# A change to a kernel

A Trainium2 kernel in raw Bass. Each change is traced through the code before it is run; then its result is given, and at the end why.

## The inputs

From the reference program:

~~~python
kernel_name = 'mk_adj_ffn_d1_adj_256_9159a9'
~~~

The reference program's inputs, by name, type and shape:

~~~text
x: float32 [8, 2048, 256]
adj: int32 [2048, 2048]
L0_gnn_W: float32 [256, 256]
L0_gnn_a: float32 [512, 1]
L0_ffn_router_w1: float32 [256, 128]
L0_ffn_router_b1: float32 [128]
L0_ffn_router_w2: float32 [128, 6]
L0_ffn_router_b2: float32 [6]
L0_ffn_expert_w1: float32 [6, 256, 256]
L0_ffn_expert_b1: float32 [6, 256]
L0_ffn_expert_w2: float32 [6, 256, 256]
L0_ffn_expert_b2: float32 [6, 256]
L0_ffn_expert_w3: float32 [6, 256, 256]
L0_ffn_expert_b3: float32 [6, 256]
~~~

## The kernel

This version passes the check below. Parts that the changes do not touch are left out, as marked.

~~~python
from contextlib import ExitStack
import numpy as np
import concourse.bass as bass
from concourse import mybir
ALU = mybir.AluOpType
ACT = mybir.ActivationFunctionType
AX = mybir.AxisListType
RMAX = bass.bass_isa.ReduceOp.max
F32 = mybir.dt.float32
F32R = mybir.dt.float32r
BF16 = mybir.dt.bfloat16
U8 = mybir.dt.uint8
I32 = mybir.dt.int32
U32 = mybir.dt.uint32
P = 128
BATCH, NODES, FEAT = 8, 2048, 256
TOKENS = BATCH * NODES
KF = FEAT // P
TILES = TOKENS // P
BT = NODES // P
GT = 2
GROUPS = TILES // GT
BG = BT // GT
GW = GT * P
EXPERTS, LAYERS, RH = 6, 3, 128
# ... lines 26 to 36 stand in the diff
OUT_ROWS = TOKENS + CHUNK
CH = 4
NC = BT // CH
SLOTS = 2 * BT - CH
AHEAD = BG - 1
CENTER = 60.0
SLOPE = 0.2
EPS = 1e-5
SW = 2 * FEAT + 2
def at_least(eng, sem, value):
    if not (isinstance(value, int) and value <= 0):
        eng.wait_ge(sem, value)
def waits_apart(eng, passed, *waits):
    for sem, v in waits:
        at_least(eng, sem, v)
    eng.sem_inc(passed, 1)
def project_stage(nc, t, A):
    with ExitStack() as ctx:
        def sb(name, shape, dt):
            return ctx.enter_context(nc.sbuf_tensor(name, shape, dt))
        def sem(name):
            return ctx.enter_context(nc.semaphore(name))
# ... lines 59 to 77 left out
        raw = sb("adj_raw", [P, 2, NODES], I32)
# ... lines 79 to 90 left out
        ps_T = ctx.enter_context(nc.psum_tensor("ps_T", [P, 2, KF, GW], F32))
        ps_h = ctx.enter_context(nc.psum_tensor("ps_h", [P, 2, GT, 512], F32))
        ps_deg = ctx.enter_context(nc.psum_tensor("ps_deg", [P, BT, 2], F32))
        ps_misc = ctx.enter_context(nc.psum_tensor("ps_misc", [P, 512], F32))
# ... lines 95 to 101 left out
        whi_ready = sem("whi_ready")
        wlo_ready = sem("wlo_ready")
# ... lines 104 to 111 left out
        xhi_ready = sem("xhi_ready")
        xlo_ready = sem("xlo_ready")
# ... lines 114 to 138 left out
        def _(sp):
# ... lines 140 to 142 left out
            def batch(b):
                for u in range(BG):
# ... lines 145 to 147 left out
                    if u % 4 == 0:
                        k = b * 2 + u // 4
                        at_least(sp, adj_halves, (k - 1) * 2)
                        sp.dma_start(raw[:, u // 4, :], A["adjT"][k]).then_inc(adj_in[u // 4], 16)
# ... lines 152 to 158 left out
        def _(pool):
            pool.memset(t.ident[:, :], 0.0).then_inc(ident_zero, 1)
# ... lines 161 to 165 left out
            def batch(b):
                for s in range(2):
                    k = b * 2 + s
                    waits_apart(pool, adj_passed, (adj_in[s], (b + 1) * 16), (deg_counted, k - 1))
                    pool.tensor_scalar(adj_bf[:, s, :], raw[:, s, :], 0.0, None, ALU.is_gt).then_inc(adj_halves, 1)
# ... lines 171 to 176 left out
        def _(pe):
            def transposes(n, s):
                at_least(pe, xlo_ready, n - 1)
                pe.wait_ge(xn_ready, (n + 1) * GT)
                for k in range(KF):
                    for u in range(GT):
                        last = pe.transpose(ps_T[:, s, k, u * P:(u + 1) * P], xn[:, s, u, k * P:(k + 1) * P],
                                            t.ident[:, :])
                last.then_inc(transposed, 1)
            def project(n, s):
                at_least(pe, scores_copied, n - 1)
                pe.wait_ge(xlo_ready, n + 1)
                for u in range(GT):
                    for i, (l, r) in enumerate([(xT_hi, w_hi), (xT_hi, w_lo), (xT_lo, w_hi)]):
                        for k in range(KF):
                            last = pe.matmul(ps_h[:, s, u, 0:FEAT + 2], l[:, s, k, u * P:(u + 1) * P], r[:, k, :],
                                             start=(i == 0 and k == 0), stop=(i == 2 and k == KF - 1))
                last.then_inc(h_ready, 1)
            def count(b, s):
                k = b * 2 + s
                pe.wait_ge(adj_halves, 2 * k + 1)
                for i in range(BT):
                    last = pe.matmul(ps_deg[:, i, :], adj_bf[:, s, i * P:(i + 1) * P], ones[:, :],
                                     start=(isinstance(b, int) and s == 0 and i == 0), stop=True,
                                     skip_group_check=True)
                last.then_inc(deg_counted, 1)
# ... lines 203 to 212 left out
            pe.wait_ge(wlo_ready, 1)
# ... lines 214 to 216 left out
            for k in range(KF):
                last = pe.matmul(ps_misc[0:BATCH, 0:FEAT], bsum[:, k, :], w[:, k, 0:FEAT],
                                 start=(k == 0), stop=(k == KF - 1))
            last.then_inc(hsum_ready, 1)
            pe.wait_ge(s1_ready, 1)
            pe.wait_ge(hmean_ready, 1)
            pe.transpose(ps_misc[:, 0:TILES], s1[:, :], t.ident[:, :]).then_inc(s1T_ready, 1)
        @block.scalar
        def _(act):
            act.wait_ge(consts, 2)
            def rows(n, s):
                act.wait_ge(meanvar_ready, (n + 1) * GT)
                act.activation(std[:, s, :], meanvar[:, s, :, 1], ACT.Sqrt, bias=eps[:, 0:1]).then_inc(std_ready, 1)
            def split(n, s):
                act.wait_ge(transposed, n + 1)
                at_least(act, h_ready, n - 1)
                for k in range(KF):
                    last = act.activation(xT_hi[:, s, k, :], ps_T[:, s, k, :], ACT.Copy,
                                          accum_out=xsum[:, n, k:k + 1])
                last.then_inc(xhi_ready, 1)
            def save(n, s, n2):
                act.wait_ge(h_ready, n + 1)
                at_least(act, h_saved[s], n2 * 16)
                act.activation(hsb[:, s, :, :], ps_h[:, s, :, 0:FEAT], ACT.Copy).then_inc(h_copied, 1)
# ... lines 241 to 257 left out
            act.activation(t.col_neg[:, :], rel[:, :], ACT.Exp, scale=SLOPE).then_inc(exps_ready, 1)
# ... lines 259 to 265 left out
        def _(dve):
            dve.wait_ge(weights_in, 32)
            for s in range(2):
                for k in range(KF):
                    last = dve.tensor_tensor_reduce(junk[:, s, k, :], w[:, k, 0:FEAT], arow[:, s, :], 1.0, 0.0, ALU.mult,
# ... lines 271 to 276 left out
            def moments(n, s, n2):
# ... lines 278 to 280 left out
                waits_apart(dve, stats_passed, (stats_ready, (n + 1) * GT))
                for u in range(GT):
                    dve.bn_aggr(meanvar[:, s, u, :], stats[:, s, u, :]).then_inc(meanvar_ready, 1)
            def normalise(n, s):
# ... lines 285 to 288 left out
                for u in range(GT):
                    dve.tensor_scalar(xn[:, s, u, :], xin[:, s, u, :], meanvar[:, s, u, 0:1], rstd[:, s, u:u + 1],
                                      ALU.subtract, ALU.mult).then_inc(xn_ready, 1)
            def split(n, s):
                dve.wait_ge(xhi_ready, n + 1)
                at_least(dve, h_ready, n - 1)
                dve.tensor_tensor(xT_lo[:, s, :, :], ps_T[:, s, :, :], xT_hi[:, s, :, :].bitcast(F32), ALU.subtract
                                  ).then_inc(xlo_ready, 1)
# ... lines 297 to 308 left out
            dve.wait_ge(xhi_ready, GROUPS)
# ... lines 310 to 315 left out
            dve.tensor_scalar(t.neg_s2[:, :], s2, -1.0, None, ALU.mult).then_inc(tail, 1)
            dve.wait_ge(deg_counted, BT)
            dve.tensor_scalar(t.alone[:, :], ps_deg[:, :, 0], 0.0, None, ALU.is_equal).then_inc(tail, 1)
            dve.wait_ge(hsum_ready, 1)
            dve.tensor_scalar(hmean[:, :], ps_misc[0:BATCH, 0:FEAT], 1.0 / NODES, None, ALU.mult).then_inc(hmean_ready, 1)
# ... lines 321 to 326 left out
            dve.tensor_tensor(of_batch(rel), s2.rearrange("p (b t) -> p b t", b=BATCH), peak, ALU.subtract).then_inc(tail, 1)
            dve.tensor_tensor(of_batch(q), score[:, :, 0].rearrange("p (b t) -> p b t", b=BATCH), peak, ALU.add).then_inc(tail, 1)
            dve.wait_ge(tail, 4)
            dve.tensor_scalar(relc[:, :], rel[:, :], CENTER, None, ALU.add).then_inc(exp_in, 1)
            dve.tensor_scalar(qs[:, :], q[:, :], SLOPE, None, ALU.mult).then_inc(tail, 1)
            dve.tensor_scalar(qc[:, :], q[:, :], -CENTER, None, ALU.add).then_inc(tail, 1)
# ... lines 333 to 335 left out
            dve.tensor_tensor(qs[:, :], qs[:, :], top[:, :], ALU.subtract).then_inc(tail, 1)
            dve.wait_ge(tail, 8)
            dve.tensor_tensor(qc[:, :], qc[:, :], top[:, :], ALU.subtract).then_inc(exp_in, 1)
# ... lines 339 to 342 left out
            for i, col in enumerate((t.col_pos, t.col_neg)):
                dve.tensor_tensor(t.col_parts[:, :, i, 1], col[:, :], t.col_parts[:, :, i, 0].bitcast(F32),
                                  ALU.subtract).then_inc(tail, 1)
def attend_stage(nc, t, A):
    with ExitStack() as ctx:
        def sb(name, shape, dt):
            return ctx.enter_context(nc.sbuf_tensor(name, shape, dt))
        def sem(name):
            return ctx.enter_context(nc.semaphore(name))
        def psum(name, shape):
            return ctx.enter_context(nc.psum_tensor(name, shape, F32))
# ... lines 354 to 358 left out
        hin = sb("hin", [P, GT, FEAT], F32)
# ... lines 360 to 452 left out
        zero_saved = sem("zero_saved")
# ... lines 454 to 457 left out
        def pipeline(eng, body, start=0):
# ... lines 459 to 472 left out
        def half(n, s):
            return (n - s) // 2 if isinstance(n, int) else (n - s) // 2
        @block.sync
        def _(sp):
# ... lines 477 to 481 left out
            def load_h(m):
                at_least(sp, lo_ready, m * 2 * GT)
                sp.dma_start(hin[:, :, :], A["h"][m]).then_inc(h_in, 16)
            load_h(0)
            with sp.Fori(1, AHEAD) as m:
                load_h(m)
            def body(n, s, ahead):
                if runs(n):
                    at_least(sp, mp_ready, (n - 1) * BT)
                    sp.dma_start(s1row[:, s, :], A["s1_rows"][n].to_broadcast([P, GW])).then_inc(s1_in[s], 16)
                    if not isinstance(n, int) or n >= 2:
# ... lines 493 to 500 left out
                if runs(n):
                    if not isinstance(n, int) or n >= 2:
                        sp.wait_ge(x1_saved[s], half(n, s) * 16)
                        sp.wait_ge(xn_ready, (n - 1) * GT)
                    sp.dma_start(xres[:, s, :, :], A["x"][n]).then_inc(xr_in[s], 16)
            pipeline(sp, body)
            for s in range(2):
                sp.wait_ge(x1_saved[s], GROUPS // 2 * 16)
# ... lines 509 to 517 stand in the diff
            pool.memset(ones[:, :], 1.0).then_inc(const_zero, 1)
            pool.memset(logits[:, :, :], -3.0e38).then_inc(const_zero, 1)
            pool.iota(iota_e[:, :], [[1, EXPERTS]], base=0, channel_multiplier=0,
                      allow_small_or_imprecise_dtypes=True).then_inc(const_zero, 1)
            pool.iota(rank[:, 1, 1, 1, :], [[STRIDE, EXPERTS]], base=0, channel_multiplier=0,
                      allow_small_or_imprecise_dtypes=True).then_inc(const_zero, 1)
            pool.iota(xrow[:, 1, :, C_TOKEN], [[P, GT]], base=-GW, channel_multiplier=1,
# ... lines 525 to 528 left out
            def body(n, s, ahead):
                if runs(n):
                    for c in range(NC):
                        r = slice(c * CH, (c + 1) * CH)
                        pool.wait_ge(adj_ready, n * NC + c + 1)
                        pool.wait_ge(mp_ready, n * BT + (c + 1) * CH)
                        pool.tensor_tensor(mask_neg[:, r, :], mask_neg[:, r, :].bitcast(F32),
                                           mask_pos[:, r, :].bitcast(F32), ALU.subtract).then_inc(mm_ready, 1)
                if runs(n, 3):
                    m = n - 3
                    o = 1 - s
                    waits_apart(pool, pos_passed, (pos_ready, m + 1))
                    for u in range(GT):
                        for k in range(TOPK):
                            pool.indirect_dma_start(
                                A["lists"], bass.IndirectOffsetOnAxis(ap=pos[:, o, u, k:k + 1].bitcast(U32), axis=0),
                                xrow[:, o, u, :], None, bounds_check=LIST_ROWS - 1).then_inc(scattered[o], 16)
            pipeline(pool, body)
            for s in range(2):
                pool.wait_ge(scattered[s], GROUPS // 2 * 16 * GT * TOPK)
        @block.tensor
        def _(pe):
            def attend(n, c):
# ... lines 552 to 558 left out
                for u in range(GT):
                    if c == 0:
                        at_least(pe, att_ready, (n - 1) * GT + u + 1)
                    for j in range(c * CH, (c + 1) * CH):
                        slot = (n // BG * BT + c * CH) % SLOTS + j % CH
                        for i, (mask, acc) in enumerate(((mask_pos, u_pos[u]), (mask_neg, u_neg[u]))):
                            st = mask[:, j, u * P:(u + 1) * P]
                            pe.matmul(acc[:, 0:FEAT + 2], st, scaled[:, slot, i, 0:FEAT + 2], start=(j == 0), stop=False,
                                      skip_group_check=True)
                            last = pe.matmul(acc[:, 0:FEAT], st, scaled[:, slot, i, FEAT + 2:SW], start=False,
                                             stop=(j == BT - 1), skip_group_check=True)
                    if u == 1:
                        last.then_inc(masks_used, 1)
                    if u == 0 and c == NC - 1:
                        last.then_inc(u_ready, 1)
            def turn_rows(m, s):
                pe.wait_ge(xn_ready, (m + 1) * GT)
                at_least(pe, xT_copied, m)
                for k in range(KF):
                    for u in range(GT):
                        last = pe.transpose(ps_xT[:, k, u * P:(u + 1) * P], xrow[:, s, u, k * P:(k + 1) * P],
                                            t.ident[:, :])
                last.then_inc(xT_ready, 1)
            def router_hidden(m):
                pe.wait_ge(xT_copied, m + 1)
                at_least(pe, rh_copied, m)
                for k in range(KF):
                    last = pe.matmul(ps_rh[:, 0:GW], wr1[:, k, :], xT[:, k, :], start=(k == 0), stop=(k == KF - 1))
                last.then_inc(rh_ready, 1)
            def router_logits(m):
                pe.wait_ge(rh_copied, m + 1)
                at_least(pe, route, (m - 1) * STEPS + R_LOGITS)
                for u in range(GT):
                    last = pe.matmul(lg[:, u, 0:EXPERTS], rh[:, u * P:(u + 1) * P], wr2[:, :], start=(u == 0),
                                     stop=True, skip_group_check=True)
                last.then_inc(logits_ready, 1)
            def count_ranks(m):
                pe.wait_ge(sel_ready, m + 1)
                for i, w in enumerate((tri, ones)):
                    last = pe.matmul(ps_rk[:, i * GT * EXPERTS:(i + 1) * GT * EXPERTS], w[:, :],
                                     sel[:, :, :], start=(i == 0), stop=True, skip_group_check=True)
                last.then_inc(rank_ready, 1)
# ... lines 601 to 620 left out
        def _(act):
            act.wait_ge(const_zero, 6)
            act.wait_ge(small_in, 64)
            def scale(m):
                act.wait_ge(h_in, (m + 1) * 16)
                for u in range(GT):
                    slot = (m * GT + u) % SLOTS
                    for i, col in enumerate((t.col_pos, t.col_neg)):
                        act.activation(scaled[:, slot, i, 0:FEAT], hin[:, u, :], ACT.Copy,
                                       scale=col[:, bass.ds(m * GT + u, 1)]).then_inc(hi_ready, 1)
                act.activation(scaled[:, bass.ds(m * GT % SLOTS, GT), :, FEAT:FEAT + 2],
                               t.col_parts[:, bass.ds(m * GT, GT), :, :].bitcast(F32), ACT.Copy).then_inc(parts_ready, 1)
# ... lines 633 to 639 left out
            def body(n, s, ahead):
# ... lines 641 to 646 left out
                if runs(n, 1):
                    m = n - 1
                    for u in range(GT):
# ... lines 650 to 654 left out
                        act.activation(att[:, u, :], u_pos[u][:, 0:FEAT + 2], ACT.Copy,
                                       scale=t.row_pos[:, bass.ds(m * GT + u, 1)]).then_inc(v_ready, 1)
# ... lines 657 to 659 left out
                if runs(n, 2):
                    act.wait_ge(xT_ready, n - 2 + 1)
                    act.activation(xT[:, :, :], ps_xT[:, :, :], ACT.Copy).then_inc(xT_copied, 1)
# ... lines 663 to 675 left out
                if runs(n, 2):
                    act.wait_ge(rh_ready, n - 2 + 1)
                    act.activation(rh[:, :], ps_rh[:, 0:GW], ACT.Relu, bias=br1[:, 0:1]).then_inc(rh_copied, 1)
# ... lines 679 to 681 left out
                if runs(n, 1):
                    act.wait_ge(meanvar_ready, (m + 1) * GT)
                    act.activation(std[:, :], meanvar[:, :, 1], ACT.Sqrt, bias=eps[:, 0:1]).then_inc(std_ready, 1)
            pipeline(act, body)
        @block.vector
        def _(dve):
            def scale(m):
# ... lines 689 to 698 left out
            def masks_of(n, s):
                def mask(j):
                    if not runs(n):
                        return
                    if j == 0:
                        dve.wait_ge(s1_in[s], (half(n, s) + 1) * 16)
# ... lines 705 to 711 left out
            def take_out(m, s, u):
                dve.wait_ge(v_ready, m * GT + u + 1)
                dve.scalar_tensor_tensor(att[:, u, :], u_neg[u][:, 0:FEAT + 2], t.row_neg[:, bass.ds(m * GT + u, 1)],
                                         att[:, u, :], ALU.mult, ALU.add).then_inc(att_ready, 1)
            def finish_a(m, s, mask):
                tile = (m % BG) * GT
                dve.wait_ge(att_ready, (m + 1) * GT)
                dve.tensor_tensor(den[:, :], att[:, :, FEAT], att[:, :, FEAT + 1], ALU.add).then_inc(den_ready, 1)
                dve.wait_ge(hm_in[s], (half(m, s) + 1) * 16)
                for u in range(GT):
                    dve.scalar_tensor_tensor(att[:, u, 0:FEAT], hmean[:, s, :], t.alone[:, bass.ds(tile + u, 1)],
                                             att[:, u, 0:FEAT], ALU.mult, ALU.add).then_inc(mean_added, 1)
                dve.wait_ge(den_ready, m + 1)
                dve.tensor_tensor(den1[:, :], den[:, :], t.alone[:, bass.ds(tile, GT)], ALU.add).then_inc(den1_ready, 1)
# ... lines 726 to 733 left out
            def residual(m, s):
                dve.wait_ge(elu_ready, m + 1)
                dve.wait_ge(xr_in[s], (half(m, s) + 1) * 16)
                dve.scalar_tensor_tensor(xres[:, s, :, :], expo[:, :, :], -1.0, xres[:, s, :, :], ALU.add, ALU.add
                                         ).then_inc(x1_ready, 1)
            def moments(m, s):
# ... lines 740 to 742 left out
                waits_apart(dve, stats_passed, (stats_ready, (m + 1) * GT))
                for u in range(GT):
                    dve.bn_aggr(meanvar[:, u, :], stats[:, u, :]).then_inc(meanvar_ready, 1)
            def normalise(m, s, mask):
# ... lines 747 to 751 left out
                for u in range(GT):
                    dve.tensor_scalar(xrow[:, s, u, 0:FEAT], xres[:, s, u, :], meanvar[:, u, 0:1], rstd[:, u:u + 1],
                                      ALU.subtract, ALU.mult).then_inc(xn_ready, 1)
# ... lines 755 to 758 left out
            def choose(m, s, mask):
# ... lines 760 to 765 left out
                waits_apart(dve, route_passed, (route, m * STEPS + R_LOGITS))
# ... lines 767 to 769 left out
                waits_apart(dve, route_passed, (route, m * STEPS + R_BEST1))
# ... lines 771 to 786 left out
                dve.tensor_tensor(sel[:, :, :], chosen[:, :, 0, :], chosen[:, :, 1, :], ALU.add).then_inc(sel_ready, 1)
# ... lines 788 to 874 left out
            dve.memset(hin[:, :, :], 0.0).then_inc(zero_ready, 1)
            dve.wait_ge(route, GROUPS * STEPS)
            dve.tensor_copy(t.ends[:, :], rank[:, 1, 1, 1, :]).then_inc(counts_ready, 1)
def pad_stage(nc, t):
    with ExitStack() as ctx:
# ... lines 880 to 883 left out
        def _(pool):
            pool.memset(t.pad[:, :, :], 0.0).then_inc(pad_zero, 1)
            pool.wait_ge(pad_zero, 1)
            pool.iota(t.pad[:, :, C_TOKEN], [[1, CU]], base=TOKENS, channel_multiplier=CU,
                      allow_small_or_imprecise_dtypes=True).then_inc(pad_ready, 1)
            pool.wait_ge(pad_ready, 1)
def expert_stage(nc, t, A):
    with ExitStack() as ctx:
        def sb(name, shape, dt):
            return ctx.enter_context(nc.sbuf_tensor(name, shape, dt))
        def sem(name):
            return ctx.enter_context(nc.semaphore(name))
        def psum(name, shape):
            return ctx.enter_context(nc.psum_tensor(name, shape, F32))
# ... lines 898 to 917 stand in the diff
        counts = sb("counts", [P, EXPERTS], F32)
        more = sb("more", [P, EXPERTS, TOKENS // CHUNK], F32)
        chunks = sb("chunks", [P, EXPERTS], F32)
        upto = sb("upto", [P, EXPERTS], F32)
        passed = sb("passed", [P, CHUNKS, EXPERTS], F32)
        passed_n = sb("passed_n", [P, CHUNKS, EXPERTS], F32)
        owner = sb("owner", [P, CHUNKS], F32)
        before = sb("before", [P, CHUNKS], F32)
        offset = sb("offset", [P, CHUNKS], F32)
        base = sb("base", [P, CHUNKS], F32)
        owner5 = sb("owner5", [P, CHUNKS], F32)
# ... lines 929 to 940 stand in the diff
        plan_ready = sem("plan_ready")
        pads_saved = sem("pads_saved")
        rows_in = [sem(f"rows_in{i}") for i in range(2)]
        cur_ready = sem("cur_ready")
        bias_ready = sem("bias_ready")
        x_turned = sem("x_turned")
        xhi_ready = sem("xhi3_ready")
        xlo_ready = sem("xlo3_ready")
        z_ready = sem("z_ready")
        relu_ready = sem("relu_ready")
        ahi_ready = sem("ahi_ready")
        alo_ready = sem("alo_ready")
        first_ready = sem("first_ready")
        weight_ready = sem("weight_ready")
        token_ready = sem("token_ready")
        out_ready = sem("out_ready")
# ... lines 957 to 988 stand in the diff
                sp.dma_start(A["lists"][bass.ds(end, CHUNK), :].rearrange("(p u) f -> p u f", p=P), t.pad[:, :, :]
# ... lines 990 to 1002 stand in the diff
            pool.iota(iota_m[:, :], [[CHUNK, TOKENS // CHUNK]], base=0, channel_multiplier=0,
                      allow_small_or_imprecise_dtypes=True).then_inc(consts, 1)
            pool.iota(iota_c[:, :], [[1, CHUNKS]], base=0, channel_multiplier=0,
                      allow_small_or_imprecise_dtypes=True).then_inc(consts, 1)
# ... lines 1007 to 1095 stand in the diff
            def next_step(v, ins):
                ins.then_inc(plan, 1)
                dve.wait_ge(plan, v)
            dve.wait_ge(consts, 3)
            next_step(1, dve.tensor_tensor(counts[:, :], t.ends[:, :], starts[:, :], ALU.subtract))
            next_step(2, dve.tensor_tensor(
                more[:, :, :], counts[:, :].unsqueeze(2).to_broadcast([P, EXPERTS, TOKENS // CHUNK]),
                iota_m[:, :].unsqueeze(1).to_broadcast([P, EXPERTS, TOKENS // CHUNK]), ALU.is_gt))
            next_step(3, dve.tensor_reduce(chunks[:, :], more[:, :, :], AX.X, ALU.add))
            next_step(4, dve.tensor_copy(upto[:, 0:1], chunks[:, 0:1]))
            for e in range(1, EXPERTS):
                next_step(4 + e, dve.tensor_tensor(upto[:, e:e + 1], upto[:, e - 1:e], chunks[:, e:e + 1], ALU.add))
            wide = [P, CHUNKS, EXPERTS]
            next_step(10, dve.tensor_tensor(passed[:, :, :], iota_c[:, :].unsqueeze(2).to_broadcast(wide),
                                            upto[:, :].unsqueeze(1).to_broadcast(wide), ALU.is_ge))
            next_step(11, dve.tensor_tensor(passed_n[:, :, :], passed[:, :, :],
                                            chunks[:, :].unsqueeze(1).to_broadcast(wide), ALU.mult))
            next_step(12, dve.tensor_reduce(owner[:, :], passed[:, :, :], AX.X, ALU.add))
            next_step(13, dve.tensor_reduce(before[:, :], passed_n[:, :, :], AX.X, ALU.add))
            next_step(14, dve.tensor_tensor(offset[:, :], iota_c[:, :], before[:, :], ALU.subtract))
            next_step(15, dve.tensor_scalar(offset[:, :], offset[:, :], float(CHUNK), None, ALU.mult))
            next_step(16, dve.scalar_tensor_tensor(base[:, :], owner[:, :], float(STRIDE), offset[:, :], ALU.mult, ALU.add))
            next_step(17, dve.tensor_scalar(base[:, :], base[:, :], float(IDLE), None, ALU.min))
            next_step(18, dve.tensor_scalar(owner5[:, :], owner[:, :], float(EXPERTS - 1), None, ALU.min))
            next_step(19, dve.tensor_copy(base_i[:, :], base[:, :]))
            next_step(20, dve.tensor_copy(ends_i[:, :], t.ends[:, :]))
# ... lines 1122 to 1172 stand in the diff
def build(nc, A):
    with ExitStack() as ctx:
        def sb(name, shape, dt):
            return ctx.enter_context(nc.sbuf_tensor(name, shape, dt))
        k = Kept()
        k.ident = sb("ident", [P, P], F32)
        k.ends = sb("ends", [P, EXPERTS], F32)
# ... lines 1180 to 1192 left out
        k.pad = sb("pad", [P, CU, ROW], F32)
        pad_stage(nc, k)
        expert_stage(nc, k, A)
_INS = [("x", (TOKENS, FEAT), F32), ("adjT", (NODES, NODES), I32), ("L0_gnn_W", (FEAT, FEAT), F32),
# ... lines 1197 to 1200 left out
def kernel(**inputs):
# ... lines 1202 to 1208 left out
        args[name] = nc.dram_tensor(name, shape, dt, kind="ExternalInput").ap()
    out = nc.dram_tensor("out", (OUT_ROWS, FEAT), F32, kind="ExternalOutput").ap()
    tokens = "(n u p) f -> n p u f"
    A = {
        "x": args["x"].rearrange(tokens, u=GT, p=P),
        "adjT": args["adjT"].rearrange("(k p) i -> k p i", p=P),
        "W": args["L0_gnn_W"], "a": args["L0_gnn_a"], "out": out,
# ... lines 1216 to 1223 stand in the diff
        "b2": args["L0_ffn_expert_b2"], "b3": args["L0_ffn_expert_b3"],
        "lists": nc.dram_tensor("lists", (LIST_ROWS, ROW), F32, kind="Internal").ap(),
        "h": nc.dram_tensor("h", (GROUPS, P, GT, FEAT), F32, kind="Internal").ap(),
    }
    s1 = nc.dram_tensor("s1_rows", (TOKENS,), F32, kind="Internal").ap()
    A["s1_save"] = s1.rearrange("(t p) -> t p", p=P)
    A["s1_rows"] = s1.rearrange("(n one i) -> n one i", one=1, i=GW)
# ... lines 1231 to 1233 left out
    return r.results[0]["out"][:TOKENS].reshape(BATCH, NODES, FEAT)
~~~

## The check

Each version is built for the chip and then run in the instruction-level simulator with its race detector on. The run must end, and the outputs must be finite and agree with the reference within bounds. A version can fail by a data race, a semaphore race, a deadlock, NaN or inf, wrong values, a read of memory that it has not written, or a refusal by the build. The simulator fills memory that was never written with NaN and refuses most reads of bytes that still belong to an earlier tile.

## Change 1, to the kernel above

~~~diff
--- before.py
+++ after.py
@@ -26,11 +26,11 @@
 TOPK = 2
 ROW = FEAT + 4
 C_W2, C_DW, C_TOKEN, C_FIRST = range(FEAT, ROW)
-CHUNK = 1024
+CHUNK = 512
 CU = CHUNK // P
-HALF = 512
-HU = HALF // P
-CHUNKS = TOPK * TOKENS // CHUNK + EXPERTS - 1
+PAIR = 2
+TURNS = -(-(TOPK * TOKENS // CHUNK + EXPERTS - 1) // PAIR)
+CHUNKS = TURNS * PAIR
 STRIDE = TOKENS + CHUNK
 IDLE = EXPERTS * STRIDE
 LIST_ROWS = IDLE + CHUNK
@@ -509,9 +509,7 @@
             sp.wait_ge(zero_ready, 1)
             sp.dma_start(A["out_pad"], hin[:, :, :]).then_inc(zero_saved, 16)
             sp.dma_start(A["out_pad2"], hin[:, :, :]).then_inc(zero_saved, 16)
-            sp.dma_start(A["out_pad3"], hin[:, :, :]).then_inc(zero_saved, 16)
-            sp.dma_start(A["out_pad4"], hin[:, :, :]).then_inc(zero_saved, 16)
-            sp.wait_ge(zero_saved, 64)
+            sp.wait_ge(zero_saved, 32)
         @block.gpsimd
         def _(pool):
             pool.memset(eps[:, :], EPS).then_inc(const_zero, 1)
@@ -898,20 +896,20 @@
         M = FEAT // P
         all_hi = sb("all_hi", [P, EXPERTS, LAYERS, KF, FEAT], F32R)
         all_lo = sb("all_lo", [P, EXPERTS, LAYERS, KF, FEAT], F32R)
-        cur_hi = sb("cur_hi", [P, 2, LAYERS, KF, FEAT], F32R)
-        cur_lo = sb("cur_lo", [P, 2, LAYERS, KF, FEAT], F32R)
+        cur_hi = sb("cur_hi", [P, 2, PAIR, 2, KF, FEAT], F32R)
+        cur_lo = sb("cur_lo", [P, 2, PAIR, 2, KF, FEAT], F32R)
         bias_all = sb("bias_all", [P, 2, EXPERTS, M], F32)
-        bias = sb("bias", [P, 2, 2, M], F32)
+        bias = sb("bias", [P, 2, PAIR, 2, M], F32)
         b3 = sb("b3", [P, EXPERTS, FEAT], F32)
-        rows = sb("rows", [P, 2, CU, ROW], F32)
-        act_hi = [sb(f"act_hi{i}", [P, KF, HALF], F32R) for i in range(4)]
-        act_lo = [sb(f"act_lo{i}", [P, KF, HALF], F32R) for i in range(4)]
-        relu = sb("relu", [P, 2, HALF], F32)
-        y = sb("y", [P, 2, CU, FEAT], F32)
-        raw = [sb(f"w_raw{i}", [P, KF, FEAT], F32) for i in range(2)]
-        first = sb("first", [P, 2, CU], F32)
-        weight = sb("weight", [P, 2, CU], F32)
-        token = sb("token", [P, 2, CU], I32)
+        rows = sb("rows", [P, 2, PAIR, CU, ROW], F32)
+        x_hi, a1_hi, a2_hi = ([sb(f"{n}_hi{h}", [P, KF, CHUNK], F32R) for h in range(PAIR)] for n in ("x", "a1", "a2"))
+        x_lo, a1_lo, a2_lo = ([sb(f"{n}_lo{h}", [P, KF, CHUNK], F32R) for h in range(PAIR)] for n in ("x", "a1", "a2"))
+        relu = sb("relu", [P, 2, CHUNK], F32)
+        y = sb("y", [P, 2, PAIR, CU, FEAT], F32)
+        RAWS = 2 * PAIR * CU // KF
+        first = sb("first", [P, 2, PAIR, CU], F32)
+        weight = sb("weight", [P, 2, PAIR, CU], F32)
+        token = sb("token", [P, 2, PAIR, CU], I32)
         iota_m = sb("iota_m", [P, TOKENS // CHUNK], F32)
         iota_c = sb("iota_c", [P, CHUNKS], F32)
         starts = sb("starts", [P, EXPERTS], F32)
@@ -929,12 +927,12 @@
         base_i = sb("base_i", [P, CHUNKS], I32)
         owner_i = sb("owner_i", [P, CHUNKS], I32)
         ends_i = sb("ends_i", [P, EXPERTS], I32)
-        ps_x = [psum(f"ps_x{k}", [P, HALF]) for k in range(KF)]
-        ps_a = [[psum(f"ps_a{h}{m}", [P, HALF]) for m in range(M)] for h in range(2)]
-        ps_y = [psum(f"ps_y{i}", [P, 512]) for i in range(2)]
+        ps_x = [psum(f"ps_x{k}", [P, CHUNK]) for k in range(KF)]
+        ps_a = [[psum(f"ps_a{h}{m}", [P, CHUNK]) for m in range(M)] for h in range(PAIR)]
+        ps_y = [psum(f"ps_y{i}", [P, 2, FEAT]) for i in range(CU // 2)]
         consts = sem("consts3")
         biases_in = sem("biases_in")
-        raw_in = [sem(f"raw_in{i}") for i in range(2)]
+        raw_in = [sem(f"raw_in{i}") for i in range(RAWS)]
         whi_ready = sem("whi3_ready")
         wlo_ready = sem("wlo3_ready")
         plan = sem("plan")
@@ -957,32 +955,40 @@
         y_scaled = sem("y_scaled")
         y_ready = sem("y_ready")
         added = sem("added")
-        out_passed = sem("out_passed")
+        add_passed = sem("add_passed")
         load_passed = sem("load_passed")
-        ZC = 2 * 2 * M
+        ZC = 2 * PAIR * M
+        TU = PAIR * CU
         block = ctx.enter_context(nc.Block())
         def turns(eng, body):
             body(0, 0)
             body(1, 1)
-            with eng.Fori(1, CHUNKS // 2) as i:
+            with eng.Fori(1, (TURNS - 1) // 2) as i:
                 body(i * 2, 0)
                 body(i * 2 + 1, 1)
-            for c in range(CHUNKS // 2 * 2, CHUNKS):
+            for c in range((TURNS - 1) // 2 * 2, TURNS):
                 body(c, c % 2)
+        def follows(c):
+            return not isinstance(c, int) or c + 1 < TURNS
         def half(c, s):
             return (c - s) // 2
+        def raw(n):
+            r = n % RAWS
+            per = CU // KF
+            return y[:, r // (PAIR * per), r // per % PAIR, r % per * KF:(r % per + 1) * KF, :]
         @block.sync
         def _(sp):
+            def load_weights(n):
+                e, l = n // LAYERS, n % LAYERS
+                at_least(sp, wlo_ready, n - RAWS + 1)
+                sp.dma_start(raw(n), A["w"][l][e].rearrange("(k p) f -> p k f", p=P)).then_inc(raw_in[n % RAWS], 16)
+            for n in range(RAWS):
+                load_weights(n)
             with nc.allow_non_contiguous_dma(reason="biases, one number for each partition"):
                 sp.dma_start(bias_all[:, 0, :, :], A["b1"].rearrange("e (m p) -> p e m", p=P)).then_inc(biases_in, 16)
                 sp.dma_start(bias_all[:, 1, :, :], A["b2"].rearrange("e (m p) -> p e m", p=P)).then_inc(biases_in, 16)
             sp.dma_start(b3[:, :, :], A["b3"].rearrange("(one e) f -> one e f", one=1).to_broadcast([P, EXPERTS, FEAT])
                          ).then_inc(biases_in, 16)
-            for n in range(EXPERTS * LAYERS):
-                e, l = n // LAYERS, n % LAYERS
-                at_least(sp, wlo_ready, n - 1)
-                sp.dma_start(raw[n % 2][:, :, :], A["w"][l][e].rearrange("(k p) f -> p k f", p=P)
-                             ).then_inc(raw_in[n % 2], 16)
             sp.wait_ge(plan_ready, 1)
             for e in range(EXPERTS):
                 end = sp.value_load(ends_i[0:1, e:e + 1], min_val=e * STRIDE, max_val=e * STRIDE + TOKENS)
@@ -990,13 +996,18 @@
                              ).then_inc(pads_saved, 16)
             sp.dma_start(A["lists"][IDLE:LIST_ROWS, :].rearrange("(p u) f -> p u f", p=P), t.pad[:, :, :]
                          ).then_inc(pads_saved, 16)
+            for n in range(RAWS, EXPERTS * LAYERS):
+                load_weights(n)
             sp.wait_ge(pads_saved, 16 * (EXPERTS + 1))
             def turn(c, s):
-                start = sp.value_load(base_i[0:1, bass.ds(c, 1)], min_val=0, max_val=IDLE)
-                waits_apart(sp, load_passed, (token_ready, c - 1))
-                waits_apart(sp, load_passed, (x_turned, (c - 1) * 2))
-                sp.dma_start(rows[:, s, :, :], A["lists"][bass.ds(start, CHUNK), :].rearrange("(p u) f -> p u f", p=P)
-                             ).then_inc(rows_in[s], 16)
+                starts_at = [sp.value_load(base_i[0:1, bass.ds(c * PAIR + h, 1)], min_val=0, max_val=IDLE)
+                             for h in range(PAIR)]
+                waits_apart(sp, load_passed, (token_ready, (c - 1) * PAIR))
+                waits_apart(sp, load_passed, (x_turned, (c - 1) * PAIR))
+                for h in range(PAIR):
+                    sp.dma_start(rows[:, s, h, :, :],
+                                 A["lists"][bass.ds(starts_at[h], CHUNK), :].rearrange("(p u) f -> p u f", p=P)
+                                 ).then_inc(rows_in[s], 16)
             turns(sp, turn)
         @block.gpsimd
         def _(pool):
@@ -1007,89 +1018,107 @@
             pool.iota(starts[:, :], [[STRIDE, EXPERTS]], base=0, channel_multiplier=0,
                       allow_small_or_imprecise_dtypes=True).then_inc(consts, 1)
             def turn(c, s):
-                waits_apart(pool, out_passed, (token_ready, c + 1))
-                for u in range(CU):
-                    waits_apart(pool, out_passed, (y_ready, c * CU + u + 1), (added, c * CU * 16))
-                    pool.indirect_dma_start(A["out"], bass.IndirectOffsetOnAxis(ap=token[:, s, u:u + 1].bitcast(U32), axis=0),
-                                            y[:, s, u, :], None, bounds_check=OUT_ROWS - 1, compute_op=ALU.add
-                                            ).then_inc(added, 16)
+                for h in range(PAIR):
+                    waits_apart(pool, add_passed, (token_ready, c * PAIR + h + 1))
+                    for u in range(CU):
+                        waits_apart(pool, add_passed, (y_ready, c * TU + h * CU + u + 1),
+                                    (added, (c * PAIR + h) * CU * 16))
+                        pool.indirect_dma_start(
+                            A["out"], bass.IndirectOffsetOnAxis(ap=token[:, s, h, u:u + 1].bitcast(U32), axis=0),
+                            y[:, s, h, u, :], None, bounds_check=OUT_ROWS - 1, compute_op=ALU.add).then_inc(added, 16)
             turns(pool, turn)
             pool.wait_ge(added, CHUNKS * CU * 16)
         @block.tensor
         def _(pe):
-            def turn_x(c, s, h):
-                at_least(pe, xlo_ready, c * 2 + h)
+            def turn_rows(c, s, h):
+                at_least(pe, xlo_ready, c * PAIR + h)
                 if h == 0:
-                    pe.wait_ge(rows_in[s], (half(c, s) + 1) * 16)
+                    pe.wait_ge(rows_in[s], (half(c, s) + 1) * 16 * PAIR)
                 for k in range(KF):
-                    for u in range(HU):
-                        last = pe.transpose(ps_x[k][:, u * P:(u + 1) * P],
-                                            rows[:, s, h * HU + u, k * P:(k + 1) * P], t.ident[:, :])
+                    for u in range(CU):
+                        last = pe.transpose(ps_x[k][:, u * P:(u + 1) * P], rows[:, s, h, u, k * P:(k + 1) * P],
+                                            t.ident[:, :])
                 last.then_inc(x_turned, 1)
-            def product(out, pairs):
-                n = len(pairs)
-                for i, (l, r) in enumerate(pairs):
-                    last = pe.matmul(out, l, r, start=(i == 0), stop=(i == n - 1))
-                return last
             def layer(c, s, l, h):
                 if l == 0:
-                    pe.wait_ge(xlo_ready, c * 2 + h + 1)
-                    if h == 0:
-                        pe.wait_ge(cur_ready, (c + 1) * 2)
+                    a_hi, a_lo = x_hi[h], x_lo[h]
+                    pe.wait_ge(xlo_ready, c * PAIR + h + 1)
+                    pe.wait_ge(cur_ready, (c * PAIR + h + 1) * 2)
                 else:
+                    a_hi, a_lo = a1_hi[h], a1_lo[h]
                     pe.wait_ge(alo_ready, c * ZC + (h + 1) * M)
-                src = h + 2 * l
                 for m in range(M):
-                    at_least(pe, relu_ready, c * ZC + (l - 1) * 2 * M + h * M + m + 1)
-                    cols = slice(m * P, (m + 1) * P)
-                    product(ps_a[h][m][:, :],
-                            [(w[:, s, l, k, cols], a[src][:, k, :]) for w, a in
-                             ((cur_hi, act_hi), (cur_lo, act_hi), (cur_hi, act_lo)) for k in range(KF)]
-                            ).then_inc(z_ready, 1)
-            def last_layer(c, s, h):
-                pe.wait_ge(alo_ready, c * ZC + 2 * M + (h + 1) * M)
-                for u in range(HU):
-                    n = h * HU + u
-                    at_least(pe, y_scaled, c * CU + n - 1)
+                    at_least(pe, ahi_ready, c * ZC + (l - 1) * PAIR * M + h * M + m + 1)
+                    products = [(w[:, s, h, l, k, m * P:(m + 1) * P], a[:, k, :]) for w, a in
+                                ((cur_hi, a_hi), (cur_lo, a_hi), (cur_hi, a_lo)) for k in range(KF)]
+                    for i, (w, a) in enumerate(products):
+                        last = pe.matmul(ps_a[h][m][:, :], w, a, start=(i == 0), stop=(i == len(products) - 1))
+                    last.then_inc(z_ready, 1)
+            def last_layer(c, s, h, e):
+                pe.wait_ge(alo_ready, c * ZC + (PAIR + h + 1) * M)
+                for u in range(CU):
+                    n = c * TU + h * CU + u
+                    if u % 2 == 0:
+                        at_least(pe, y_scaled, n - CU + 2)
                     tok = slice(u * P, (u + 1) * P)
-                    product(ps_y[n % 2][:, 0:FEAT],
-                            [(a[h][:, k, tok], w[:, s, 2, k, :]) for a, w in
-                             ((act_hi, cur_hi), (act_hi, cur_lo), (act_lo, cur_hi)) for k in range(KF)]
-                            ).then_inc(out_ready, 1)
+                    products = [(a[h][:, k, tok], w[:, bass.ds(e, 1), 2, k, :].squeeze(1)) for a, w in
+                                ((a2_hi, all_hi), (a2_hi, all_lo), (a2_lo, all_hi)) for k in range(KF)]
+                    for i, (a, w) in enumerate(products):
+                        last = pe.matmul(ps_y[u // 2][:, u % 2, :], a, w, start=(i == 0 and u % 2 == 0),
+                                         stop=(i == len(products) - 1), skip_group_check=True)
+                    last.then_inc(out_ready, 1)
             def turn(c, s):
-                turn_x(c, s, 0)
-                turn_x(c, s, 1)
+                experts = [pe.value_load(owner_i[0:1, bass.ds(c * PAIR + h, 1)], min_val=0, max_val=EXPERTS - 1)
+                           for h in range(PAIR)]
                 for l in range(2):
-                    for h in range(2):
+                    for h in range(PAIR):
                         layer(c, s, l, h)
-                for h in range(2):
-                    last_layer(c, s, h)
+                for h in range(PAIR):
+                    if follows(c):
+                        turn_rows(c + 1, 1 - s, h)
+                    last_layer(c, s, h, experts[h])
+            pe.wait_ge(plan_ready, 1)
+            for h in range(PAIR):
+                turn_rows(0, 0, h)
             turns(pe, turn)
         @block.scalar
         def _(act):
-            act.wait_ge(biases_in, 48)
+            for n in range(EXPERTS * LAYERS):
+                e, l = n // LAYERS, n % LAYERS
+                act.wait_ge(raw_in[n % RAWS], (n // RAWS + 1) * 16)
+                act.activation(all_hi[:, e, l, :, :], raw(n), ACT.Copy).then_inc(whi_ready, 1)
+            def split_rows(c, h):
+                act.wait_ge(x_turned, c * PAIR + h + 1)
+                for k in range(KF):
+                    last = act.activation(x_hi[h][:, k, :], ps_x[k][:, :], ACT.Copy)
+                last.then_inc(xhi_ready, 1)
             def turn(c, s):
-                for h in range(2):
-                    act.wait_ge(x_turned, c * 2 + h + 1)
-                    at_least(act, out_ready, (c - 1) * CU + (h + 1) * HU)
-                    for k in range(KF):
-                        act.activation(act_hi[h][:, k, :], ps_x[k][:, :], ACT.Copy).then_inc(xhi_ready, 1)
-                act.wait_ge(bias_ready, c + 1)
-                for l in range(2):
-                    for h in range(2):
+                act.wait_ge(bias_ready, (c + 1) * PAIR)
+                for l, a_hi in enumerate((a1_hi, a2_hi)):
+                    for h in range(PAIR):
                         for m in range(M):
-                            i = l * 2 * M + h * M + m
+                            i = (l * PAIR + h) * M + m
                             act.wait_ge(z_ready, c * ZC + i + 1)
                             at_least(act, alo_ready, c * ZC + i - 1)
-                            act.activation(relu[:, m, :], ps_a[h][m][:, :], ACT.Relu, bias=bias[:, s, l, m:m + 1]
-                                           ).then_inc(relu_ready, 1)
-                act.wait_ge(weight_ready, c + 1)
-                for n in range(CU):
-                    act.wait_ge(out_ready, c * CU + n + 1)
-                    if n == 0:
-                        at_least(act, added, (c - 1) * CU * 16)
-                    act.activation(y[:, s, n, :], ps_y[n % 2][:, 0:FEAT], ACT.Copy, scale=weight[:, s, n:n + 1]
-                                   ).then_inc(y_scaled, 1)
+                            act.activation(relu[:, i % 2, :], ps_a[h][m][:, :], ACT.Relu,
+                                           bias=bias[:, s, h, l, m:m + 1]).then_inc(relu_ready, 1)
+                            act.activation(a_hi[h][:, m, :], ps_a[h][m][:, :], ACT.Relu,
+                                           bias=bias[:, s, h, l, m:m + 1]).then_inc(ahi_ready, 1)
+                for h in range(PAIR):
+                    if follows(c):
+                        split_rows(c + 1, h)
+                    act.wait_ge(weight_ready, c * PAIR + h + 1)
+                    for u in range(CU):
+                        n = c * TU + h * CU + u
+                        if u % 2 == 0:
+                            act.wait_ge(out_ready, n + 2)
+                        if h == 0 and u == 0:
+                            at_least(act, added, (c - 1) * TU * 16)
+                        act.activation(y[:, s, h, u, :], ps_y[u // 2][:, u % 2, :], ACT.Copy,
+                                       scale=weight[:, s, h, u:u + 1]).then_inc(y_scaled, 1)
+            for h in range(PAIR):
+                split_rows(0, h)
+            act.wait_ge(wlo_ready, EXPERTS * LAYERS)
             turns(act, turn)
         @block.vector
         def _(dve):
@@ -1122,51 +1151,69 @@
             dve.tensor_copy(owner_i[:, :], owner5[:, :]).then_inc(plan_ready, 1)
             for n in range(EXPERTS * LAYERS):
                 e, l = n // LAYERS, n % LAYERS
-                dve.wait_ge(raw_in[n % 2], (n // 2 + 1) * 16)
-                dve.tensor_copy(all_hi[:, e, l, :, :], raw[n % 2][:, :, :]).then_inc(whi_ready, 1)
                 dve.wait_ge(whi_ready, n + 1)
-                dve.tensor_tensor(all_lo[:, e, l, :, :], raw[n % 2][:, :, :], all_hi[:, e, l, :, :].bitcast(F32),
-                                  ALU.subtract).then_inc(wlo_ready, 1)
+                dve.tensor_tensor(all_lo[:, e, l, :, :], raw(n), all_hi[:, e, l, :, :].bitcast(F32), ALU.subtract
+                                  ).then_inc(wlo_ready, 1)
             dve.wait_ge(wlo_ready, EXPERTS * LAYERS)
             dve.wait_ge(biases_in, 48)
             dve.wait_ge(plan_ready, 1)
+            def take_expert(c, s):
+                experts = [dve.value_load(owner_i[0:1, bass.ds(c * PAIR + h, 1)], min_val=0, max_val=EXPERTS - 1)
+                           for h in range(PAIR)]
+                at_least(dve, z_ready, (c - 1) * ZC)
+                for h, e in enumerate(experts):
+                    for cur, whole in ((cur_hi, all_hi), (cur_lo, all_lo)):
+                        dve.tensor_copy(cur[:, s, h, :, :, :], whole[:, bass.ds(e, 1), 0:2, :, :].squeeze(1).bitcast(F32)
+                                        ).then_inc(cur_ready, 1)
+                at_least(dve, ahi_ready, (c - 1) * ZC)
+                for h, e in enumerate(experts):
+                    dve.tensor_copy(bias[:, s, h, :, :], bias_all[:, :, bass.ds(e, 1), :].squeeze(2)).then_inc(bias_ready, 1)
+            def take_weights(c, s):
+                dve.wait_ge(rows_in[s], (half(c, s) + 1) * 16 * PAIR)
+                for h in range(PAIR):
+                    q = c * PAIR + h
+                    dve.tensor_scalar(first[:, s, h, :], rows[:, s, h, :, C_FIRST], owner5[:, bass.ds(q, 1)], None,
+                                      ALU.is_equal).then_inc(first_ready, 1)
+                dve.wait_ge(first_ready, (2 * c + 1) * PAIR)
+                dve.tensor_tensor(first[:, s, :, :], first[:, s, :, :], rows[:, s, :, :, C_DW], ALU.mult
+                                  ).then_inc(first_ready, PAIR)
+                dve.wait_ge(first_ready, (2 * c + 2) * PAIR)
+                at_least(dve, y_scaled, (c - 1) * TU)
+                dve.tensor_tensor(weight[:, s, :, :], first[:, s, :, :], rows[:, s, :, :, C_W2], ALU.add
+                                  ).then_inc(weight_ready, PAIR)
+                at_least(dve, added, (c - 1) * TU * 16)
+                dve.tensor_copy(token[:, s, :, :], rows[:, s, :, :, C_TOKEN]).then_inc(token_ready, PAIR)
+            def split_rows(c, h):
+                dve.wait_ge(xhi_ready, c * PAIR + h + 1)
+                for k in range(KF):
+                    last = dve.tensor_tensor(x_lo[h][:, k, :], ps_x[k][:, :], x_hi[h][:, k, :].bitcast(F32), ALU.subtract)
+                last.then_inc(xlo_ready, 1)
             def turn(c, s):
-                e = dve.value_load(owner_i[0:1, bass.ds(c, 1)], min_val=0, max_val=EXPERTS - 1)
-                at_least(dve, out_ready, (c - 1) * CU)
-                dve.tensor_copy(cur_hi[:, s, :, :, :], all_hi[:, bass.ds(e, 1), :, :, :].squeeze(1).bitcast(F32)).then_inc(cur_ready, 1)
-                dve.tensor_copy(cur_lo[:, s, :, :, :], all_lo[:, bass.ds(e, 1), :, :, :].squeeze(1).bitcast(F32)).then_inc(cur_ready, 1)
-                at_least(dve, relu_ready, (c - 1) * ZC)
-                dve.tensor_copy(bias[:, s, :, :], bias_all[:, :, bass.ds(e, 1), :].squeeze(2)).then_inc(bias_ready, 1)
-                for h in range(2):
-                    for k in range(KF):
-                        dve.wait_ge(xhi_ready, (c * 2 + h) * KF + k + 1)
-                        last = dve.tensor_tensor(act_lo[h][:, k, :], ps_x[k][:, :], act_hi[h][:, k, :].bitcast(F32),
-                                                 ALU.subtract)
-                    last.then_inc(xlo_ready, 1)
-                dve.wait_ge(rows_in[s], (half(c, s) + 1) * 16)
-                dve.tensor_scalar(first[:, s, :], rows[:, s, :, C_FIRST], owner5[:, bass.ds(c, 1)], None, ALU.is_equal
-                                  ).then_inc(first_ready, 1)
-                dve.wait_ge(first_ready, 2 * c + 1)
-                dve.tensor_tensor(first[:, s, :], first[:, s, :], rows[:, s, :, C_DW], ALU.mult).then_inc(first_ready, 1)
-                dve.wait_ge(first_ready, 2 * c + 2)
-                at_least(dve, y_scaled, (c - 1) * CU)
-                dve.tensor_tensor(weight[:, s, :], first[:, s, :], rows[:, s, :, C_W2], ALU.add).then_inc(weight_ready, 1)
-                at_least(dve, added, (c - 1) * CU * 16)
-                dve.tensor_copy(token[:, s, :], rows[:, s, :, C_TOKEN]).then_inc(token_ready, 1)
-                for l in range(2):
-                    for h in range(2):
+                experts = [dve.value_load(owner_i[0:1, bass.ds(c * PAIR + h, 1)], min_val=0, max_val=EXPERTS - 1)
+                           for h in range(PAIR)]
+                if follows(c):
+                    take_expert(c + 1, 1 - s)
+                for l, (a_hi, a_lo) in enumerate(((a1_hi, a1_lo), (a2_hi, a2_lo))):
+                    for h in range(PAIR):
                         for m in range(M):
-                            i = l * 2 * M + h * M + m
-                            dst = h + 2 * (1 - l)
-                            dve.wait_ge(relu_ready, c * ZC + i + 1)
-                            dve.tensor_copy(act_hi[dst][:, m, :], relu[:, m, :]).then_inc(ahi_ready, 1)
+                            i = (l * PAIR + h) * M + m
                             dve.wait_ge(ahi_ready, c * ZC + i + 1)
-                            dve.tensor_tensor(act_lo[dst][:, m, :], relu[:, m, :], act_hi[dst][:, m, :].bitcast(F32),
+                            dve.tensor_tensor(a_lo[h][:, m, :], relu[:, i % 2, :], a_hi[h][:, m, :].bitcast(F32),
                                               ALU.subtract).then_inc(alo_ready, 1)
-                for n in range(CU):
-                    dve.wait_ge(y_scaled, c * CU + n + 1)
-                    dve.scalar_tensor_tensor(y[:, s, n, :], b3[:, bass.ds(e, 1), :].squeeze(1), weight[:, s, n:n + 1],
-                                             y[:, s, n, :], ALU.mult, ALU.add).then_inc(y_ready, 1)
+                if follows(c):
+                    take_weights(c + 1, 1 - s)
+                for h in range(PAIR):
+                    if follows(c):
+                        split_rows(c + 1, h)
+                    for u in range(CU):
+                        dve.wait_ge(y_scaled, c * TU + h * CU + u + 1)
+                        dve.scalar_tensor_tensor(y[:, s, h, u, :], b3[:, bass.ds(experts[h], 1), :].squeeze(1),
+                                                 weight[:, s, h, u:u + 1], y[:, s, h, u, :], ALU.mult, ALU.add
+                                                 ).then_inc(y_ready, 1)
+            take_expert(0, 0)
+            take_weights(0, 0)
+            for h in range(PAIR):
+                split_rows(0, h)
             turns(dve, turn)
 class Kept:
     pass
@@ -1216,8 +1263,6 @@
         "x1": out[0:TOKENS, :].rearrange(tokens, u=GT, p=P),
         "out_pad": out[TOKENS:TOKENS+GW, :].rearrange("(u p) f -> p u f", u=GT),
         "out_pad2": out[TOKENS+GW:TOKENS+2*GW, :].rearrange("(u p) f -> p u f", u=GT),
-        "out_pad3": out[TOKENS+2*GW:TOKENS+3*GW, :].rearrange("(u p) f -> p u f", u=GT),
-        "out_pad4": out[TOKENS+3*GW:TOKENS+4*GW, :].rearrange("(u p) f -> p u f", u=GT),
         "router_w1": args["L0_ffn_router_w1"], "router_b1": args["L0_ffn_router_b1"],
         "router_w2": args["L0_ffn_router_w2"], "router_b2": args["L0_ffn_router_b2"],
         "w": [args[f"L0_ffn_expert_w{i}"] for i in (1, 2, 3)], "b1": args["L0_ffn_expert_b1"],
~~~

### Trace

1. Hunks in order.
- Constants: CHUNK 512, CU 4, PAIR 2, TURNS = ceil(69/2) = 35, CHUNKS 70, STRIDE 16896, OUT_ROWS 16896.
- attend_stage: two pad stores dropped, `zero_saved` wait 32.
- SBUF: `cur_*`, `bias`, `rows`, `y`, `first`, `weight`, `token` gain a PAIR dim; x/a1/a2 hi/lo replace `act_*`; RAWS = 8·2/2... = 2·2·4//2 = 8.
- PSUM: `ps_x` 2, `ps_a` 4, `ps_y` 2 of [P,2,256].
- `raw_in` has 8 semaphores; ZC 8, TU 8; new `turns`, `follows`, `raw(n)` inside `y`.
- SP: weight loads split around the pad stores; two row loads a turn.
- Pool: scatter over h, u.
- PE: `turn_rows` one turn ahead, layer 3 reads `all_*` at a register index.
- ACT: writes `all_hi` and `a_hi`; DVE: `take_expert`, `take_weights`, `split_rows` one turn ahead.
- `out_pad3/4` removed.

2. Output pads. Rows 16384..16895 are 2·GW = 512, covered by two stores; 32 matches. Pad tokens run TOKENS + 4p + u ≤ 16895.

3. `turns`. 0, 1 static; `Fori(1, 17)` gives 2..33; `range(34, 35)` gives 34. In the loop `follows` is true, and c+1 ≤ 34 is valid. Index (34·2+1) = 69 < CHUNKS.

4. Space per partition. `all_*` 2·36864, `cur_*` 2·16384, `b3` 6144, `rows` 16640, six activation pairs 12·4096 = 49152, `relu` 4096, `y` 16384, `passed` 2·1680, `pad` 4160, small ones about 4 KiB: near 210,500. The old total had `cur` 24576, act 32768, raw 4096: growth is 8192 + 16384 − 4096 = 20480. In bytes: 73728 + 32768 + 6144 + 16640 + 49152 + 4096 + 16384 = 198912; `bias_all` 96, `bias` 64, first/weight/token 192, `iota_m` 128, `more` 768, `passed` pair 3360, eight CHUNKS-wide rows 2240, five EXPERTS rows 120 give 6968; `pad` 4160, `ident` 512, `ends` 24. Sum 210576 against about 212,800: about 2,200 spare. The other kept tensors (lines 1180 to 1192) are left out, so the total cannot be closed. PSUM is 8 banks.

5. `raw(n)`. per = 2; r = 0..7 maps to `y[:, r//4, r//2%2, 0:2 or 2:4, :]`, eight disjoint blocks. SP waits `wlo_ready >= n-7`, that is DVE's subtract for n−8, which followed `whi_ready`; both readers are done. ACT waits `raw_in[n%8] >= (n//8+1)*16`, one DMA per semaphore in flight. ACT first writes `y` after `act.wait_ge(wlo_ready, 18)`. Is there a cycle? SP loads 0..7, waits `plan_ready`, which DVE gives before its weight loop without needing weights. None.

6. Removed `act.wait_ge(biases_in, 48)`: ACT reads only `bias`, after `bias_ready`, and DVE waits `biases_in` first. PE's `value_load` follows `pe.wait_ge(plan_ready, 1)`. PE's read of `all_*` layer 2 follows `cur_ready`, given after DVE's wait on `wlo_ready` 18.

7. `rows_in[s]`: two DMAs per turn, waited at (half+1)·32, the full count. Slot reuse: turn c waits `token_ready` and `x_turned` ≥ (c−1)·2, the end of turn c−2's readers. At c=2 both are 2, from the prologues. `token` is DVE's last read, and the earlier reads precede it on the FIFO queue.

8. `ps_x`: `turn_rows(c,h)` waits `xlo_ready >= 2c+h`, the DVE split of the previous chunk, which followed ACT's `xhi_ready`. DVE reads only after both ACT copies, so no bank is shared. `x_hi[h]` for c+1 is written after ACT waited `z_ready` for all of turn c; `x_lo` follows `xhi_ready`.

9. `ps_a`: wait `ahi_ready >= 8c + 4(l−1) + 2h + m + 1`. c=0, l=1, h=0, m=0: 1, ACT's second read of i=0. c=1, l=0: 5, the layer-1 read of turn 0. `ahi` is the later ACT read, so it covers both. `relu[:, i%2]` is rewritten after `alo_ready >= 8c+i−1`, DVE's read of i−2; DVE waits `ahi_ready`, issued after the relu write on ACT's FIFO queue.

10. `a1_hi[h]` in turn c follows `z_ready` of (c, 0, h), and the Trainium skill, "TensorE: Matmul & The Clock Gate", states that matmuls complete in program order, so turn c−1's layer 1 is done. `a2_hi[h]` follows `z_ready` of (c,1), after `last_layer(c−1)` on PE. DVE's reads of old `a_hi` are covered by `alo_ready >= 8c+i−1`. Closed.

11. `ps_y`: two groups per bank, `start` only at even u. The Trainium skill, "PSUM — Partial Sum Buffer", allows this for disjoint columns: the odd group finds clear bits and overwrites. ACT waits `out_ready >= n+2`, so both groups are finished. PE waits `y_scaled >= n−2` at even u: n=4 needs 2, items 0 and 1, the previous users of bank 0; n=6 needs 4. Last n=278 needs 276. No overlap of PE and ACT on a bank.

12. `cur`/`bias` reuse. `take_expert(c+1)` waits `z_ready >= 8c` and `ahi_ready >= 8c`, the end of turn c−1, last user of that slot. `cur_ready` counts 2 per h, matching (2c+h+1)·2; `bias_ready` (c+1)·2 matches.

13. `first_ready`: 2 + 2 per turn. c=0 waits 2 then 4; c=1 waits 6 then 8. Values step 4→5→6→8, each wait hit exactly. `weight_ready` and `token_ready` step by 2, and waiters ask for odd values 2c+1. Only one increment can meet such a wait, the single +2, so it is unambiguous. The rewrite of `weight[:, s]` waits `y_scaled >= (c−1)·8`; DVE's own reads of it from turn c−2 come before the DVE instructions whose increments its `first_ready` waits count. `token[:, s]` waits `added >= (c−1)·128`.

14. Are those `added` waits unambiguous? Pool holds chunk q until `added >= 64q`, so no later chunk's DMA is in flight below a multiple of 64; 128(c−1) is such a multiple. Within a chunk tokens are unique, and chunks are serialised, so accumulates never overlap. ACT's rewrite of `y[:, s]` waits the same value. Final 70·64 matches.

15. Deadlock, turn c. DVE `take_weights(c+1)` needs `added >= 128c`, needing `y_ready` of turn c−1, already given, and `rows_in` for c+1, needing `token_ready`, `x_turned` ≥ 2c, met. Tail order on all three engines: turn h0, split h0, last layer h0, scale; turn h1 needs `xlo_ready` of (c+1, 0), which DVE gives before waiting `y_scaled`. ACT's `weight_ready` for c came a turn earlier. No cycle.

16. Legality. A register-indexed F32R `all_hi` slice is the moving operand in `last_layer`; the Trainium skill does not say whether the builder accepts it. ACT writing F32R from PSUM or SBUF is an SBUF output of 4 bytes. Idle chunks: `base` clamps to IDLE, owner to 5, pad weights 0, so zeros are added.

17. Forecast. No printed line shows a race, a bad count or a cycle. The riskiest access is PE rewriting a shared `ps_y` bank, closed by `at_least(pe, y_scaled, n - CU + 2)`. The open risks are build refusals: about 2,200 spare bytes before unseen kept tensors, and the dynamic matmul operand. A pass is expected.

Verdict before the run: it passes the check (chance of passing: 62 in 100).

### Result

The version passed the check.

## Why change 1 passed

A near version failed with a data race:

~~~text
PsumBankConflict: PSUM bank conflict (core 0): Activation READ(ps_y0) and the earlier PE WRITE(ps_y0) both use PSUM bank 6, partitions 0-31, and nothing orders them: the earlier instruction is PE instruction #10199 and engine Activation is only synchronized with PE instructions through #10193.
Prior Instruction I-8129 :  PE Matmult out=[dt.float32@ps_y0_set+256:[[512, 128], [1, 256]]] in=[dt.float32r@all_hi_set:R[PE_tmp_8113][[9216, 128], [1, 256]], dt.float32r@a2_lo0_set+640:[[1024, 128], [1, 128]]] start_tensor_calc=False stop_tensor_calc=True tile_size=(128, 128) tile_position=(0, 0)  update:S[out_ready]++1
[cut]
~~~

From that version to this one:

~~~diff
--- before.py
+++ after.py
@@ -1111,5 +1111,6 @@
                     for u in range(CU):
                         n = c * TU + h * CU + u
-                        act.wait_ge(out_ready, n + 1)
+                        if u % 2 == 0:
+                            act.wait_ge(out_ready, n + 2)
                         if h == 0 and u == 0:
                             at_least(act, added, (c - 1) * TU * 16)
~~~

The most fragile place is `ps_y`. The change makes each tile `[P, 2, FEAT]`, 512 fp32, one whole bank, so groups `u` and `u + 1` share it: `ps_y[u // 2][:, u % 2, :]`. The Trainium skill, "PSUM — Partial Sum Buffer", states that two engines on one bank and quadrant at once collide, even at disjoint columns, and that readers then get wrong data.

The guard is `act.wait_ge(out_ready, n + 2)` under `if u % 2 == 0`. `out_ready` rises once per group, on its last matmul, so at n = 0 ACT waits for 2 and both groups are complete before either half is read. The other direction is held by `at_least(pe, y_scaled, n - CU + 2)`.

The near version waited `out_ready, n + 1`. At even `u` ACT could read columns 0 to 255 while PE still wrote the odd group. The message names that writer: I-8129 writes `ps_y0_set+256` and updates `out_ready`, and ACT is synchronized through #10193, six instructions short of #10199, one group of six matmuls. The reader's own line is cut, but that count fits only the u = 0 copy: the writer's operand `a2_lo0_set+640` is h = 0, k = 1, u = 1, and a wait one group short of it is the wait of u = 0. In the earlier kernel `ps_y[n % 2][:, 0:FEAT]` held one group per bank, so `c * CU + n + 1` sufficed. The chip: not run.

The trace in hindsight. The forecast was right. Step 11 decided it: "ACT waits `out_ready >= n+2`, so both groups are finished". One count is off: step 4's "growth is 8192 + 16384 − 4096 = 20480" leaves out `pad`, which falls from 8320 to 4160 bytes, and the small tensors, which grow by 3120, so the printed tensors grow by 19440. The sum 210576 stands. Step 4 rested on left-out kept tensors, step 16 on unknown builder behaviour. The result settles both for the build: the space fits, and the register-indexed `all_hi` operand is accepted, as I-8129 also shows. Step 17 named PE's rewrite as riskiest; the near run failed on ACT's read side of the same bank.

To carry over. When a change packs two matmul groups into one PSUM bank, check that the reader's wait counts the last group written to that bank, not only its own columns, and that PE's reuse waits for both reads.
